# A change to a kernel

A Trainium2 kernel in raw Bass. Each change is traced through the code before it is run; then its result is given, and at the end why.

## The inputs

From the reference program:

~~~python
kernel_name = 'mk_audio_tower_d1_tok_audfeat1024_r4_a91889'
~~~

The reference program's inputs, by name, type and shape:

~~~text
x: float32 [64, 125, 256]
L0_tok_h0: float32 [8]
L0_attn_Wq: float32 [256, 256]
L0_attn_bq: float32 [256]
L0_attn_Wk: float32 [256, 256]
L0_attn_bk: float32 [256]
L0_attn_Wv: float32 [256, 256]
L0_attn_bv: float32 [256]
L0_attn_Wo: float32 [256, 256]
L0_attn_bo: float32 [256]
L0_ffn_w_router: float32 [256, 8]
L0_ffn_w1: float32 [8, 256, 1024]
L0_ffn_b1: float32 [8, 1024]
L0_ffn_w2: float32 [8, 1024, 256]
L0_ffn_b2: float32 [8, 256]
~~~

## The kernel

This version passes the check below. Parts that the changes do not touch are left out, as marked.

~~~python
import concourse.bass as bass
from concourse import mybir
from contextlib import ExitStack
B, N_IN, D = 64, 125, 256
TAPS = 8
N_MID = (N_IN + TAPS - 1) // 2
T = (N_MID + TAPS - 1) // 2
PAD1 = (2 * (N_MID - 1) - N_IN + TAPS) // 2
PAD2 = (2 * (T - 1) - N_MID + TAPS) // 2
HEADS = 16
HD = D // HEADS
NB = 3
P = NB * T
GROUPS = -(-B // NB)
PAIRS = GROUPS // 2
LAST_BATCHES = B - NB * (GROUPS - 1)
QH = 4
QUADS = HEADS // QH
QW = QH * P
VW = HD + 1
KC = D // 128
E, K, HID = 8, 2, 1024
HC = HID // 128
TOKENS = B * T
CAP = int(1.5 * 4 * 512 * K / E)
TILE = 128
REGION = TOKENS + TILE
ROW = D + 2
SPILL = E * REGION
MAXT = TOKENS // TILE
PAD_ROW = GROUPS * P
OUT_ROWS = PAD_ROW + TILE
EPS = 1e-5
FAR = -1e30
def audio_tower(nc, x, h0, wq, bq, wk, bk, wv, bv, wo, bo, w_router, w1, b1, w2, b2, out):
    fp32, f32r, i32, u32 = mybir.dt.float32, mybir.dt.float32r, mybir.dt.int32, mybir.dt.uint32
    ALU = mybir.AluOpType
    ACT = mybir.ActivationFunctionType
    X = mybir.AxisListType.X
    ds = bass.ds
    ctx = ExitStack()
    with ctx:
        def sb(name, shape, dt=fp32):
            return ctx.enter_context(nc.sbuf_tensor(name, shape, dt))
        def sem(name):
            return ctx.enter_context(nc.semaphore(name))
        def wait(eng, semaphore, value):
            if not (isinstance(value, int) and value <= 0):
                eng.wait_ge(semaphore, value)
        passed = sem("passed")
        def stand(eng):
            eng.sem_inc(passed, 1)
        dispatch = nc.dram_tensor("dispatch", (SPILL + K * TILE, ROW), fp32).ap()
# ... lines 54 to 59 left out
        bv_bc = sb("bv_bc", [P, D])
# ... lines 61 to 65 left out
        wo_sb = sb("wo_sb", [128, KC, D])
        wr_sb = sb("wr_sb", [128, KC, E])
        ident = sb("ident", [128, 128])
        before = sb("before", [P, P])
# ... lines 70 to 98 left out
        h_sb = sb("h_sb", [P, 2, D])
        hbo = sb("hbo", [P, 2, D])
        stats = sb("stats", [P, 6])
        mv = sb("mv", [P, 2])
        var_eps = sb("var_eps", [P, 1])
        rstd = sb("rstd", [P, 1])
        xn = sb("xn", [P, D])
        xT = sb("xT", [128, KC, P])
        qT = sb("qT", [128, 2, KC, P])
        kT = sb("kT", [128, 2, 2, KC, P])
        va = sb("va", [P, 2, HEADS, VW])
        sc = sb("sc", [P, 2, QH, P])
        neg_mx = sb("neg_mx", [P, 2, QH])
        pr = sb("pr", [P, 2, QH, P])
        prT = sb("prT", [P, 2, QH, P])
        rden = sb("rden", [P, HEADS])
        cx = sb("cx", [P, HEADS, HD])
        cxT = sb("cxT", [128, KC, P])
        h2 = sb("h2", [P, 2, D])
        stats2 = sb("stats2", [P, 6])
        mv2 = sb("mv2", [P, 2])
        var_eps2 = sb("var_eps2", [P, 1])
        rstd2 = sb("rstd2", [P, 1])
# ... lines 122 to 169 left out
        banks = [ctx.enter_context(nc.psum_tensor(f"bank{i}", [128, 512], fp32)) for i in range(8)]
        ps_scores, ps_probT = banks[0:2], banks[2:4]
        ps_ctx, ps_qk, ps_xv, ps_tail = banks[4:8]
        ps_hidden, ps_y, ps_xT = banks[0:4], banks[4], banks[5]
        const_loaded, proj_loaded, b2_loaded = sem("const_loaded"), sem("proj_loaded"), sem("b2_loaded")
# ... lines 175 to 179 left out
        vec_mm, setup_done = sem("vec_mm"), sem("setup_done")
        h_mm, h_done, hbo_done = sem("h_mm"), sem("h_done"), sem("hbo_done")
        mv_done, rstd_done = sem("mv_done"), sem("rstd_done")
        xn_done, xT_mm, xT_done = sem("xn_done"), sem("xT_mm"), sem("xT_done")
        k_mm, qv_mm, k_done, q_done, v_done = sem("k_mm"), sem("qv_mm"), sem("k_done"), sem("q_done"), sem("v_done")
        s_mm, sc_done, mx_done = sem("s_mm"), sem("sc_done"), sem("mx_done")
        pr_done, prT_mm, prT_done, av_mm = sem("pr_done"), sem("prT_mm"), sem("prT_done"), sem("av_mm")
        cx_done = sem("cx_done")
        cxT_mm, cxT_done, wo_mm, h2_done = sem("cxT_mm"), sem("cxT_done"), sem("wo_mm"), sem("h2_done")
        mv2_done, rstd2_done = sem("mv2_done"), sem("rstd2_done")
        h2_stored = [sem("h2_stored0"), sem("h2_stored1")]
        row0_done, row1_done, x2T_mm, x2T_done = sem("row0_done"), sem("row1_done"), sem("x2T_mm"), sem("x2T_done")
        lg_mm, top_done, hot_done, rank_mm = sem("lg_mm"), sem("top_done"), sem("hot_done"), sem("rank_mm")
        gexp_done, rank_read, dest_done = sem("gexp_done"), sem("rank_read"), sem("dest_done")
        scattered = [sem("scattered0"), sem("scattered1")]
        tables_done, pads_scattered = sem("tables_done"), sem("pads_scattered")
# ... lines 196 to 201 left out
        ONE = 1
        act_b1 = sem("act_b1")
        def head(q, i):
            return 8 * (i // 2) + 2 * q + i % 2
        def num(g):
            return 2 * g[0] + g[1]
        def after(g):
            return (g[0], 1) if g[1] == 0 else (g[0] + 1, 0)
        def ahead_of(g):
            return (g[0] - 1, 1) if g[1] == 0 else (g[0], 0)
        def over_groups(eng, step):
            for r in (0, 1):
                step((0, r), r == 1, True)
            with eng.Fori(1, PAIRS - 1) as pair:
                for r in (0, 1):
                    step((pair, r), True, True)
            for r in (0, 1):
                step((PAIRS - 1, r), True, r == 0)
        def is_last(g):
            return isinstance(g[0], int) and num(g) == GROUPS - 1
        def load_table(eng, table, index):
            return eng.value_load(table[0:1, ds(index, 1)] if not isinstance(index, int)
                                  else table[0:1, index:index + 1], min_val=0, max_val=E * REGION)
        block = ctx.enter_context(nc.Block())
        @block.sync
        def _(sp):
            sp.dma_start(h0_bc[:, :], h0.partition_broadcast(128)).then_inc(const_loaded, 16)
            x_v = x.rearrange("b n d -> n b d")
            def load_x(g):
                dst = x_sb[:, g[1], :].rearrange("n (b d) -> n b d", b=NB)
                if is_last(g):
                    sp.dma_start(dst[:, 0:LAST_BATCHES, :], x_v[:, B - LAST_BATCHES:B, :]).then_inc(x_loaded[g[1]], 16)
                    sp.dma_start(dst[:, LAST_BATCHES:NB, :], x_v[:, 0:NB - LAST_BATCHES, :]).then_inc(x_loaded[g[1]], 16)
                else:
                    sp.dma_start(dst, x_v[:, ds(NB * num(g), NB), :]).then_inc(x_loaded[g[1]], 16)
# ... lines 237 to 240 left out
            load_x((0, 1))
            sp.dma_start(wo_sb[:, :, :], wo.rearrange("(c p) n -> p c n", p=128)).then_inc(proj_loaded, 16)
            sp.dma_start(wr_sb[:, :, :], w_router.rearrange("(c p) n -> p c n", p=128)).then_inc(proj_loaded, 16)
            sp.dma_start(st1[:, :, :], w1[0, :, :].rearrange("(c p) n -> p c n", p=128)).then_inc(stage0_loaded, 16)
# ... lines 245 to 247 left out
            def store_h2(g):
                sp.wait_ge(h2_done, num(g) + 1)
                sp.dma_start(out[ds(P * num(g), P), :], h2[:, g[1], :]).then_inc(h2_stored[g[1]], 16)
            def step(g, earlier, later):
                if not (isinstance(g[0], int) and num(g) + 2 >= GROUPS):
                    sp.wait_ge(h_mm, num(g) + 1)
                    load_x((g[0] + 1, g[1]))
                if earlier:
                    store_h2(ahead_of(g))
# ... lines 257 to 287 left out
        def _(pool):
# ... lines 289 to 297 left out
            pool.iota(experts_i[:, :], pattern=[[1, E]], base=0, channel_multiplier=0)
            pool.iota(steps_i[:, :], pattern=[[TILE, MAXT]], base=0, channel_multiplier=0).then_inc(iotas_made, 1)
            pool.memset(before[:, :], 1.0).then_inc(pool_order, 1)
            pool.memset(ones[:, :], 1.0)
            pool.memset(eps[:, :], EPS)
            pool.memset(minus_half[:, :], -0.5)
            pool.memset(va[:, :, :, :].rearrange("p a h v -> p (a h v)"), 1.0)
            pool.memset(pad_rows[:, :], 0.0).then_inc(masks_made, 1)
            pool.wait_ge(pool_order, 2)
            pool.affine_select(out=before[:, :], in_=before[:, :], compare_op=ALU.is_gt, fill=0.0, base=0,
                               pattern=[[1, P]], channel_multiplier=-1).then_inc(masks_made, 1)
            grid = score_bias[:, :, :].rearrange("p h (b k) -> p h b k", b=NB)
            pool.wait_ge(bias_scaled, 1)
            pool.affine_select(out=grid, in_=grid, compare_op=ALU.is_ge, fill=FAR, base=0,
                               pattern=[[0, HEADS], [-T, NB], [0, T]], channel_multiplier=1).then_inc(pool_order, 1)
            pool.wait_ge(pool_order, 3)
            pool.affine_select(out=grid, in_=grid, compare_op=ALU.is_ge, fill=FAR, base=T - 1,
                               pattern=[[0, HEADS], [T, NB], [0, T]], channel_multiplier=-1).then_inc(bias_masked, 1)
            def bias_rows(g):
                n = num(g)
                pool.wait_ge(h_done, n + 1)
                wait(pool, h2_done, n - 1)
                pool.tensor_tensor(hbo[:, g[1], :], h_sb[:, g[1], :], bo_bc[:, :], ALU.add).then_inc(hbo_done, 1)
            def root(g, of, m, v, r, var_ready, ready):
                pool.wait_ge(var_ready, num(g) + 1)
                pool.tensor_tensor(v[:, :], m[:, 1:2], eps[:, :], ALU.add).then_inc(of, 1)
                pool.wait_ge(of, num(g) + 1)
                pool.tensor_tensor(r[:, :], v[:, :], minus_half[:, :], ALU.pow).then_inc(ready, 1)
            var1, var2 = sem("var1"), sem("var2")
            def root1(g):
                root(g, var1, mv, var_eps, rstd, mv_done, rstd_done)
            def root2(g):
                root(g, var2, mv2, var_eps2, rstd2, mv2_done, rstd2_done)
# ... lines 331 to 333 left out
            def split(slot, e):
                if isinstance(e, int) and e == 0:
                    pool.wait_ge(stage0_loaded, 32)
                else:
                    pool.wait_ge(stage_loaded, 32 * e)
                stand(pool)
                pool.tensor_copy(w1h[:, slot, :, :], st1[:, :, :]).then_inc(pool_order, 1)
                pool.tensor_copy(w2h[:, slot, :, :], st2[:, :, :]).then_inc(pool_order, 1)
                pool.wait_ge(pool_order, 3 + 2 * e + 1)
                pool.tensor_tensor(w1l[:, slot, :, :], st1[:, :, :], w1h[:, slot, :, :].bitcast(fp32),
                                   ALU.subtract).then_inc(w1_split, 1)
                pool.wait_ge(pool_order, 3 + 2 * e + 2)
                pool.tensor_tensor(w2l[:, slot, :, :], st2[:, :, :], w2h[:, slot, :, :].bitcast(fp32),
                                   ALU.subtract).then_inc(w2_split, 1)
            def stage(e):
                pool.wait_ge(w1_split, e)
                stand(pool)
                pool.dma_start(st1[:, :, :], w1[ds(e, 1), :, :].rearrange("e (c p) n -> p (e c) n", p=128))\
                    .then_inc(stage_loaded, 16)
                pool.wait_ge(w2_split, e)
                stand(pool)
                pool.dma_start(st2[:, :, :], w2[ds(e, 1), :, :].rearrange("e (c p) n -> p (e c) n", p=128))\
                    .then_inc(stage_loaded, 16)
            split(0, 0)
            stage(1)
            def scatter(g):
                pool.wait_ge(dest_done, num(g) + 1)
                pool.wait_ge(row1_done, num(g) + 1)
                stand(pool)
                for k in range(K):
                    pool.indirect_dma_start(dispatch, bass.IndirectOffsetOnAxis(ap=dest[:, g[1], k:k + 1], axis=0),
                                            rows[:, g[1], k, :], None).then_inc(scattered[g[1]], 16)
            def step(g, earlier, later):
                if later:
                    root1(after(g))
                if earlier:
                    root2(ahead_of(g))
                if later:
                    bias_rows(after(g))
                if earlier:
                    scatter(ahead_of(g))
            over_groups(pool, step)
            root2((PAIRS - 1, 1))
            scatter((PAIRS - 1, 1))
            pool.wait_ge(tables_done, 1)
            for e in range(E):
# ... lines 380 to 384 left out
            def tiles(e):
                first_e = load_table(pool, first_i, e)
                last_e = load_table(pool, first_i, e + 1)
                with pool.Fori(first_e, last_e) as t:
                    pool.wait_ge(y_ready, ONE + t + 1)
                    stand(pool)
                    pool.indirect_dma_start(out, bass.IndirectOffsetOnAxis(ap=y_dest[:, 0:1], axis=0), y[:, :], None,
                                            compute_op=ALU.add).then_inc(y_added, 16)
                    pool.wait_ge(y_added, 16 * t + 16)
                    pool.sem_inc(y_free, 1)
            def split_next(e, slot):
                pool.wait_ge(y_mm, ONE + load_table(pool, first_i, e))
                split(slot, e + 1)
# ... lines 398 to 407 left out
        def _(act):
            act.dma_start(vec_rows[0:E * HC, :], b1.rearrange("e (j p) -> (e j) p", p=128)).then_inc(const_loaded, 16)
            act.dma_start(vec_rows[E * HC:E * HC + KC, :], bq.rearrange("(c p) -> c p", p=128)).then_inc(const_loaded, 16)
            act.dma_start(vec_rows[E * HC + KC:E * HC + 2 * KC, :], bk.rearrange("(c p) -> c p", p=128))\
                .then_inc(const_loaded, 16)
            act.dma_start(bv_bc[:, :], bv.partition_broadcast(P)).then_inc(const_loaded, 16)
            act.dma_start(bo_bc[:, :], bo.partition_broadcast(P)).then_inc(const_loaded, 16)
            def h_out(g):
                n = num(g)
                act.wait_ge(h_mm, n + 1)
                wait(act, hbo_done, n - 1)
                wait(act, xn_done, n - 1)
                act.activation(h_sb[:, g[1], :], ps_qk[0:P, 0:D], ACT.Copy).then_inc(h_done, 1)
            def xT_out(g):
                act.wait_ge(xT_mm, num(g) + 1)
                act.activation(xT[:, :, :].rearrange("p c n -> p (c n)"), ps_xv[:, 0:KC * P], ACT.Copy)\
                    .then_inc(xT_done, 1)
            def exp(g, q):
                n = QUADS * num(g) + q
                act.wait_ge(mx_done, n + 1)
                wait(act, prT_mm, n - 1)
                for i in range(QH):
                    last = act.activation(pr[:, q % 2, i, :], sc[:, q % 2, i, :], ACT.Exp,
                                          bias=neg_mx[:, q % 2, i:i + 1])
                last.then_inc(pr_done, 1)
            def keys_out(g):
                n = num(g)
                act.wait_ge(k_mm, n + 1)
                for c in range(KC):
                    for odd_head in (0, 1):
                        last = act.activation(kT[:, g[1], odd_head, c, :], ps_qk[:, c * P:(c + 1) * P], ACT.Identity,
                                              bias=bk_odd[:, odd_head, c:c + 1], scale=odd[:, odd_head:odd_head + 1])
                last.then_inc(k_done, 1)
            def second_row(g):
                act.wait_ge(row0_done, num(g) + 1)
                act.activation(rows[:, g[1], 1, 0:D], rows[:, g[1], 0, 0:D], ACT.Copy).then_inc(row1_done, 1)
            def probT_out(g, q):
                n = QUADS * num(g) + q
                act.wait_ge(prT_mm, n + 1)
                wait(act, av_mm, n - 1)
                act.activation(prT[:, q % 2, :, :].rearrange("p h k -> p (h k)"), ps_probT[q % 2][0:P, 0:QW], ACT.Copy)\
                    .then_inc(prT_done, 1)
            def ctxT_out(g):
                act.wait_ge(cxT_mm, num(g) + 1)
                act.activation(cxT[:, :, :].rearrange("p c n -> p (c n)"), ps_tail[:, 0:KC * P], ACT.Copy)\
                    .then_inc(cxT_done, 1)
            def x2T_out(g):
                act.wait_ge(x2T_mm, num(g) + 1)
                act.activation(x2T[:, :, :].rearrange("p c n -> p (c n)"), ps_tail[:, 0:KC * P], ACT.Copy)\
                    .then_inc(x2T_done, 1)
            def gate_exp(g):
                act.wait_ge(top_done, num(g) + 1)
                act.activation(gexp[:, :], top[:, 0:K], ACT.Exp, bias=neg_top[:, 0:1],
                               accum_out=gsum[:, 0:1]).then_inc(gexp_done, 1)
            h_out((0, 0))
            xT_out((0, 0))
            act.wait_ge(setup_done, 1)
            keys_out((0, 0))
            def step(g, earlier, later):
                if earlier:
                    ctxT_out(ahead_of(g))
                exp(g, 0)
                if later:
                    h_out(after(g))
                probT_out(g, 0)
                exp(g, 1)
                probT_out(g, 1)
                exp(g, 2)
                if later:
                    xT_out(after(g))
                probT_out(g, 2)
                if earlier:
                    x2T_out(ahead_of(g))
                    second_row(ahead_of(g))
                exp(g, 3)
                if later:
                    keys_out(after(g))
                probT_out(g, 3)
                if earlier:
                    gate_exp(ahead_of(g))
            over_groups(act, step)
            g = (PAIRS - 1, 1)
            ctxT_out(g)
            x2T_out(g)
            second_row(g)
            gate_exp(g)
            act.wait_ge(tables_done, 1)
            def x_high(n):
                act.wait_ge(xr_mm, ONE + n)
                act.activation(xh[:, :, :].rearrange("p c n -> p (c n)"), ps_xT[:, 0:KC * TILE], ACT.Copy)\
                    .then_inc(xh_done, 1)
            act.sem_inc(hf_done, ONE)
            x_high(1)
            with act.Fori(0, E) as e:
                first_e = load_table(act, first_i, e)
                act.wait_ge(hf_done, ONE + 4 * first_e)
                act.activation(b1_cur[:, :], b1_cols[:, ds(HC * e, HC)], ACT.Copy).then_inc(act_b1, 1)
                act.wait_ge(act_b1, e + 1)
                last_e = load_table(act, first_i, e + 1)
# ... lines 507 to 516 left out
        def _(dve):
            done = [0]
            def link(ins):
                done[0] += 1
                ins.then_inc(dve_order, 1)
                dve.wait_ge(dve_order, done[0])
# ... lines 523 to 555 left out
            dve.wait_ge(masks_made, 3)
            dve.tensor_scalar(pad_rows[:, D:D + 1].bitcast(i32), part[:, :], float(PAD_ROW), None, ALU.add)
            dve.tensor_copy(token[:, :], part[:, :])
            link(dve.memset(count[:, :], 0.0))
# ... lines 560 to 563 left out
            dve.wait_ge(vec_mm, 1)
            link(dve.tensor_copy(vec_cols[:, :], ps_tail[:, 0:E * HC + 2 * KC]))
            for odd_head in (0, 1):
                last = dve.tensor_scalar(bk_odd[:, odd_head, :], bk_cols, odd[:, odd_head:odd_head + 1], None, ALU.mult)
            link(last)
            dve.sem_inc(setup_done, 1)
            per_group = [0]
            FIRST_STEP, WHOLE = 2, 13
            before_steps = [0]
            def base(g):
                return before_steps[0] + FIRST_STEP - WHOLE + WHOLE * num(g)
            def glink(ins, g):
                per_group[0] += 1
                ins.then_inc(dve_order, 1)
                dve.wait_ge(dve_order, base(g) + per_group[0])
            def moments1(g, at):
                dve.wait_ge(h_done, num(g) + 1)
                glink(dve.bn_stats(stats[:, :], h_sb[:, g[1], :]), at)
                stand(dve)
                dve.bn_aggr(mv[:, :], stats[:, :]).then_inc(mv_done, 1)
            def norm1(g):
                dve.wait_ge(rstd_done, num(g) + 1)
                wait(dve, xT_mm, num(g))
                dve.tensor_scalar(xn[:, :], h_sb[:, g[1], :], mv[:, 0:1], rstd[:, 0:1], ALU.subtract, ALU.mult)\
                    .then_inc(xn_done, 1)
            def queries_values_out(g):
                n = num(g)
                r = g[1]
                dve.wait_ge(qv_mm, n + 1)
                for c in range(KC):
                    last = dve.tensor_scalar(qT[:, r, c, :], ps_xv[:, D + c * P:D + (c + 1) * P], bq_cols[:, c:c + 1],
                                             float(HD) ** -0.5, ALU.add, ALU.mult)
                last.then_inc(q_done, 1)
                dve.tensor_tensor(va[:, r, :, 0:HD], ps_xv[0:P, 0:D].rearrange("p (h d) -> p h d", h=HEADS),
                                  bv_bc[:, :].rearrange("p (h d) -> p h d", h=HEADS), ALU.add).then_inc(v_done, 1)
            def scores(g, q):
                n = QUADS * num(g) + q
                dve.wait_ge(s_mm, n + 1)
                wait(dve, pr_done, n - 1)
                dve.tensor_tensor(sc[:, q % 2, :, :].rearrange("p h k -> p (h k)"), ps_scores[q % 2][0:P, 0:QW],
                                  score_bias[:, QH * q:QH * q + QH, :].rearrange("p h k -> p (h k)"), ALU.add)\
                    .then_inc(sc_done, 1)
                dve.wait_ge(sc_done, n + 1)
                dve.tensor_reduce(neg_mx[:, q % 2, :], sc[:, q % 2, :, :], X, ALU.max, negate=True).then_inc(mx_done, 1)
            def ctx_out(g):
                n = num(g)
                dve.wait_ge(av_mm, QUADS * n + QUADS)
                cv = ps_ctx[0:P, 0:HEADS * VW].rearrange("p (h v) -> p h v", h=HEADS)
                glink(dve.reciprocal(rden[:, :], cv[:, :, HD]), g)
                wait(dve, cxT_mm, n)
                dve.tensor_tensor(cx[:, :, :], cv[:, :, 0:HD], rden[:, :].unsqueeze(2).broadcast_to([P, HEADS, HD]),
                                  ALU.mult).then_inc(cx_done, 1)
            def moments2(g, at):
                n = num(g)
                r = g[1]
                dve.wait_ge(wo_mm, n + 1)
                dve.wait_ge(hbo_done, n + 1)
                wait(dve, h2_stored[r], 16 * g[0])
                wait(dve, scattered[r], 16 * K * g[0])
                dve.tensor_tensor(h2[:, r, :], ps_tail[0:P, 0:D], hbo[:, r, :], ALU.add).then_inc(h2_done, 1)
                dve.wait_ge(h2_done, n + 1)
                glink(dve.bn_stats(stats2[:, :], h2[:, r, :]), at)
                stand(dve)
                dve.bn_aggr(mv2[:, :], stats2[:, :]).then_inc(mv2_done, 1)
            def norm2(g):
                dve.wait_ge(rstd2_done, num(g) + 1)
                dve.tensor_scalar(rows[:, g[1], 0, 0:D], h2[:, g[1], :], mv2[:, 0:1], rstd2[:, 0:1],
                                  ALU.subtract, ALU.mult).then_inc(row0_done, 1)
            def choose(g, at):
                n = num(g)
                dve.wait_ge(lg_mm, n + 1)
                glink(dve.tensor_copy(lg[:, :], ps_tail[0:P, 256:256 + E]), at)
                stand(dve)
                glink(dve.max(top[:, :], lg[:, :]), at)
                dve.tensor_scalar(neg_top[:, :], top[:, 0:1], -1.0, None, ALU.mult).then_inc(top_done, 1)
                if not (isinstance(g[0], int) and n == 0):
                    dve.tensor_scalar(token[:, :], token[:, :], float(P), None, ALU.add)
                glink(dve.max_index(top_i[:, :], top[:, :], lg[:, :]), at)
                glink(dve.tensor_copy(choice[:, :], top_i[:, 0:K]), at)
                glink(dve.tensor_tensor(hot[:, :, :], experts[0:P, :].unsqueeze(1).broadcast_to([P, K, E]),
                                        choice[:, :].unsqueeze(2).broadcast_to([P, K, E]), ALU.is_equal), at)
                if is_last(g):
                    link_last(dve.tensor_scalar(hot[:, :, :], hot[:, :, :], live[0:P, 0:1], None, ALU.mult))
                dve.tensor_tensor(hot_any[:, :], hot[:, 0, :], hot[:, 1, :], ALU.add).then_inc(hot_done, 1)
            last_links = [0]
            last_order = sem("last_order")
            def link_last(ins):
                last_links[0] += 1
                ins.then_inc(last_order, 1)
                dve.wait_ge(last_order, last_links[0])
            def place(g, at):
                n = num(g)
                r = g[1]
                dve.wait_ge(rank_mm, n + 1)
                glink(dve.tensor_tensor(pos_all[:, :], ps_tail[0:P, 264:264 + E], count[0:P, :], ALU.add), at)
                dve.tensor_tensor(count[:, :], ps_tail[:, 272:272 + E], count[:, :], ALU.add).then_inc(rank_read, 1)
                glink(dve.tensor_tensor(pos_hot[:, :, :], hot[:, :, :], pos_all[:, :].unsqueeze(1).broadcast_to([P, K, E]),
                                        ALU.mult), at)
                glink(dve.tensor_reduce(pos[:, :], pos_hot[:, :, :], X, ALU.add), at)
                dve.wait_ge(gexp_done, n + 1)
                dve.reciprocal(grec[:, :], gsum[:, :])
                dve.tensor_scalar(keep[:, :], pos[:, :], float(CAP), None, ALU.is_lt)
                glink(dve.scalar_tensor_tensor(dest_f[:, :], choice[:, :], float(REGION), pos[:, :], ALU.mult, ALU.add), at)
                if is_last(g):
                    link_last(dve.tensor_scalar(dest_f[:, :], dest_f[:, :], live[0:P, 0:1], None, ALU.mult))
                    link_last(dve.tensor_scalar(keep[:, :], keep[:, :], live[0:P, 0:1], None, ALU.mult))
                    dve.tensor_scalar(neg_top[:, :], live[0:P, :], -1.0, 1.0, ALU.mult, ALU.add)
                    link_last(dve.tensor_scalar(gate[:, :], spill[0:P, :], 1.0, None, ALU.mult))
                    link_last(dve.tensor_scalar(gate[:, :], gate[:, :], neg_top[:, 0:1], None, ALU.mult))
                    link_last(dve.tensor_tensor(dest_f[:, :], dest_f[:, :], gate[:, :], ALU.add))
                dve.tensor_copy(dest[:, r, :], dest_f[:, :])
                glink(dve.tensor_scalar(gate[:, :], gexp[:, :], grec[:, 0:1], None, ALU.mult), at)
                dve.tensor_tensor(rows[:, r, :, D + 1], gate[:, :], keep[:, :], ALU.mult)
                for k in range(K):
                    last = dve.tensor_copy(rows[:, r, k, D:D + 1].bitcast(i32), token[0:P, :])
                last.then_inc(dest_done, 1)
            def norm1_first():
                g = (0, 0)
                dve.wait_ge(h_done, 1)
                link(dve.bn_stats(stats[:, :], h_sb[:, 0, :]))
                dve.bn_aggr(mv[:, :], stats[:, :]).then_inc(mv_done, 1)
                norm1(g)
                queries_values_out(g)
            norm1_first()
            before_steps[0] = done[0]
            def step(g, earlier, later):
                per_group[0] = 0 if earlier else WHOLE - FIRST_STEP
                scores(g, 0)
                scores(g, 1)
                if later:
                    moments1(after(g), g)
                scores(g, 2)
                if earlier:
                    moments2(ahead_of(g), g)
                if later:
                    norm1(after(g))
                scores(g, 3)
                if earlier:
                    norm2(ahead_of(g))
                if later:
                    queries_values_out(after(g))
                if earlier:
                    choose(ahead_of(g), g)
                ctx_out(g)
                if earlier:
                    place(ahead_of(g), g)
            over_groups(dve, step)
            g, at = (PAIRS - 1, 1), (PAIRS, 0)
            per_group[0] = -1
            moments2(g, at)
            norm2(g)
            choose(g, at)
            place(g, at)
            done[0] = base(at) + per_group[0]
            dve.wait_ge(rank_read, GROUPS)
            dve.tensor_tensor(pad_dest[:, :], count[:, :], region[:, :], ALU.add)
            link(dve.tensor_tensor(full[:, :, :], count[:, :].unsqueeze(2).broadcast_to([128, E, MAXT]),
                                   steps[:, :].unsqueeze(1).broadcast_to([128, E, MAXT]), ALU.is_gt))
            dve.tensor_scalar(pad_dest_i[:, :], pad_dest[:, :], part[:, 0:1], None, ALU.add)
# ... lines 723 to 731 left out
            def x_low(t):
                dve.wait_ge(xr_loaded, 16 * (t + 1))
                dve.tensor_copy(meta_next[:, :], xr[:, D:ROW]).then_inc(meta_taken, 1)
                dve.wait_ge(xh_done, t + 1)
                dve.tensor_tensor(xl[:, :, :].rearrange("p c n -> p (c n)"), ps_xT[:, 0:KC * TILE],
                                  xh[:, :, :].bitcast(fp32).rearrange("p c n -> p (c n)"), ALU.subtract).then_inc(xs_done, 1)
# ... lines 738 to 742 left out
            with dve.Fori(0, E) as e:
# ... lines 744 to 747 left out
                with dve.Fori(first_e, last_e) as t:
# ... lines 749 to 758 left out
                    dve.wait_ge(y_mm, ONE + t + 1)
                    dve.tensor_tensor(yb[:, :], ps_y[:, 0:D], b2_cur[:, :], ALU.add).then_inc(y_read, 1)
                    dve.wait_ge(y_free, ONE + t)
                    dve.wait_ge(y_read, ONE + t + 1)
                    dve.tensor_copy(y_dest[:, :], meta[:, 0:1].bitcast(i32))
                    dve.tensor_scalar(y[:, :], yb[:, :], meta[:, 1:2], None, ALU.mult).then_inc(y_ready, 1)
        @block.tensor
        def _(pe):
            def transposes(dst, src, rows_, cols):
                for c in range(KC):
                    last = pe.transpose(dst[:, c * cols:(c + 1) * cols], src[:, c * 128:(c + 1) * 128],
                                        ident[0:rows_, 0:rows_])
                return last
            pe.wait_ge(levels_made, 1)
            pe.matmul(ps_qk[0:N_IN, 0:T], level1[:, :], level2[:, :], start=True, stop=True).then_inc(wave_mm, 1)
            pe.wait_ge(masks_made, 4)
            pe.wait_ge(const_loaded, 16 * 6)
            n_vec = E * HC + 2 * KC
            pe.transpose(ps_tail[:, 0:n_vec], vec_rows[0:n_vec, :], ident[0:n_vec, 0:n_vec]).then_inc(vec_mm, 1)
            pe.wait_ge(wave_made, 1)
            def wavelet(g):
                r = g[1]
                pe.wait_ge(x_loaded[r], 16 * g[0] + (32 if is_last(g) else 16))
                wait(pe, k_done, num(g))
                for b in range(NB):
                    last = pe.matmul(ps_qk[0:P, 0:D], wave[:, b, :], x_sb[:, r, b * D:(b + 1) * D],
                                     start=(b == 0), stop=(b == NB - 1))
                last.then_inc(h_mm, 1)
            def norm_T(g):
                pe.wait_ge(xn_done, num(g) + 1)
                wait(pe, v_done, num(g))
                transposes(ps_xv, xn, P, P).then_inc(xT_mm, 1)
            def qkv(g):
                pe.wait_ge(xT_done, num(g) + 1)
                def projected(dst, w):
                    for m in range(KC):
                        for c in range(KC):
                            last = pe.matmul(dst[:, m * P:(m + 1) * P], w[:, c, m * 128:(m + 1) * 128], xT[:, c, :],
                                             start=(c == 0), stop=(c == KC - 1))
                    return last
                projected(ps_qk, wk_sb).then_inc(k_mm, 1)
                projected(ps_xv[:, D:D + KC * P], wq_sb)
                for c in range(KC):
                    last = pe.matmul(ps_xv[0:P, 0:D], xT[:, c, :], wv_sb[:, c, :], start=(c == 0), stop=(c == KC - 1))
                last.then_inc(qv_mm, 1)
            def scores(g, q):
                n = QUADS * num(g) + q
                if q == 0:
                    pe.wait_ge(k_done, num(g) + 1)
                    pe.wait_ge(q_done, num(g) + 1)
                wait(pe, sc_done, n - 1)
                at = slice(32 * q, 32 * q + 32)
                for i in range(QH):
                    c, odd_head = i // 2, i % 2
                    last = pe.matmul(ps_scores[q % 2][0:P, i * P:(i + 1) * P], qT[at, g[1], c, :],
                                     kT[at, g[1], odd_head, c, :], start=True, stop=True)
                last.then_inc(s_mm, 1)
            def prob_T(g, q):
                n = QUADS * num(g) + q
                pe.wait_ge(pr_done, n + 1)
                wait(pe, prT_done, n - 1)
                for i in range(QH):
                    last = pe.transpose(ps_probT[q % 2][0:P, i * P:(i + 1) * P], pr[:, q % 2, i, :], ident[0:P, 0:P])
                last.then_inc(prT_mm, 1)
            def values(g, q):
                n = QUADS * num(g) + q
                pe.wait_ge(prT_done, n + 1)
                if q == 0:
                    pe.wait_ge(v_done, num(g) + 1)
                    wait(pe, cx_done, num(g))
                for i in range(QH):
                    h = head(q, i)
                    last = pe.matmul(ps_ctx[0:P, h * VW:(h + 1) * VW], prT[:, q % 2, i, :], va[:, g[1], h, :],
                                     start=True, stop=True)
                last.then_inc(av_mm, 1)
            def ctx_T(g):
                pe.wait_ge(cx_done, num(g) + 1)
                wait(pe, rank_read, num(g))
                transposes(ps_tail, cx[:, :, :].rearrange("p h d -> p (h d)"), P, P).then_inc(cxT_mm, 1)
            def project(g):
                pe.wait_ge(cxT_done, num(g) + 1)
                for c in range(KC):
                    last = pe.matmul(ps_tail[0:P, 0:D], cxT[:, c, :], wo_sb[:, c, :], start=(c == 0), stop=(c == KC - 1))
                last.then_inc(wo_mm, 1)
            def norm2_T(g):
                pe.wait_ge(row0_done, num(g) + 1)
                transposes(ps_tail, rows[:, g[1], 0, :], P, P).then_inc(x2T_mm, 1)
            def route(g):
                pe.wait_ge(x2T_done, num(g) + 1)
                for c in range(KC):
                    last = pe.matmul(ps_tail[0:P, 256:256 + E], x2T[:, c, :], wr_sb[:, c, :], start=(c == 0), stop=(c == KC - 1))
                last.then_inc(lg_mm, 1)
            def rank(g):
                pe.wait_ge(hot_done, num(g) + 1)
                pe.matmul(ps_tail[0:P, 264:264 + E], before[:, :], hot_any[:, :], start=True, stop=True)
                pe.matmul(ps_tail[:, 272:272 + E], ones[:, :], hot_any[:, :], start=True, stop=True).then_inc(rank_mm, 1)
            pe.wait_ge(proj_loaded, 16 * 5)
            wavelet((0, 0))
            norm_T((0, 0))
            pe.wait_ge(setup_done, 1)
            qkv((0, 0))
            pe.wait_ge(bias_masked, 1)
            def step(g, earlier, later):
                if earlier:
                    ctx_T(ahead_of(g))
                scores(g, 0)
                scores(g, 1)
                if later:
                    wavelet(after(g))
                prob_T(g, 0)
                scores(g, 2)
                if earlier:
                    project(ahead_of(g))
                values(g, 0)
                prob_T(g, 1)
                scores(g, 3)
                values(g, 1)
                if later:
                    norm_T(after(g))
                prob_T(g, 2)
                if earlier:
                    norm2_T(ahead_of(g))
                values(g, 2)
                if later:
                    qkv(after(g))
                if earlier:
                    route(ahead_of(g))
                prob_T(g, 3)
                values(g, 3)
                if earlier:
                    rank(ahead_of(g))
            over_groups(pe, step)
            g = (PAIRS - 1, 1)
            ctx_T(g)
            project(g)
            norm2_T(g)
            route(g)
            rank(g)
            pe.wait_ge(tables_done, 1)
            def row_T(n):
                pe.wait_ge(xr_loaded, 16 * n)
                transposes(ps_xT, xr, TILE, TILE).then_inc(xr_mm, 1)
# ... lines 901 to 932 left out
_INS = ['x', 'L0_tok_h0', 'L0_attn_Wq', 'L0_attn_bq', 'L0_attn_Wk', 'L0_attn_bk', 'L0_attn_Wv', 'L0_attn_bv',
        'L0_attn_Wo', 'L0_attn_bo', 'L0_ffn_w_router', 'L0_ffn_w1', 'L0_ffn_b1', 'L0_ffn_w2', 'L0_ffn_b2']
def kernel(**inputs):
# ... lines 936 to 941 left out
    for name in _INS:
        a = _np.ascontiguousarray(inputs[name])
        arrays[f"in_{name}"] = a
        args.append(nc.dram_tensor(f"in_{name}", a.shape, _mybir.dt.from_np(a.dtype), kind="ExternalInput").ap())
    args.append(nc.dram_tensor("out_rows", (OUT_ROWS, D), _mybir.dt.float32, kind="ExternalOutput").ap())
# ... lines 947 to 950 left out
~~~

## The check

Each version is built for the chip and then run in the instruction-level simulator with its race detector on. The run must end, and the outputs must be finite and agree with the reference within bounds. A version can fail by a data race, a semaphore race, a deadlock, NaN or inf, wrong values, a read of memory that it has not written, or a refusal by the build. The simulator fills memory that was never written with NaN and refuses most reads of bytes that still belong to an earlier tile.

## Change 1, to the kernel above

~~~diff
--- before.py
+++ after.py
@@ -17,7 +17,7 @@
 QH = 4
 QUADS = HEADS // QH
 QW = QH * P
-VW = HD + 1
+HPAIRS = HEADS // 2
 KC = D // 128
 E, K, HID = 8, 2, 1024
 HC = HID // 128
@@ -106,13 +106,13 @@
         xT = sb("xT", [128, KC, P])
         qT = sb("qT", [128, 2, KC, P])
         kT = sb("kT", [128, 2, 2, KC, P])
-        va = sb("va", [P, 2, HEADS, VW])
+        va = sb("va", [P, 2, HPAIRS, 3, HD])
         sc = sb("sc", [P, 2, QH, P])
         neg_mx = sb("neg_mx", [P, 2, QH])
         pr = sb("pr", [P, 2, QH, P])
-        prT = sb("prT", [P, 2, QH, P])
-        rden = sb("rden", [P, HEADS])
-        cx = sb("cx", [P, HEADS, HD])
+        pr_sum = sb("pr_sum", [P, 2, QH])
+        rsum = sb("rsum", [P, 2, QH])
+        prT = sb("prT", [P, QUADS, QH, P])
         cxT = sb("cxT", [128, KC, P])
         h2 = sb("h2", [P, 2, D])
         stats2 = sb("stats2", [P, 6])
@@ -183,8 +183,8 @@
         xn_done, xT_mm, xT_done = sem("xn_done"), sem("xT_mm"), sem("xT_done")
         k_mm, qv_mm, k_done, q_done, v_done = sem("k_mm"), sem("qv_mm"), sem("k_done"), sem("q_done"), sem("v_done")
         s_mm, sc_done, mx_done = sem("s_mm"), sem("sc_done"), sem("mx_done")
-        pr_done, prT_mm, prT_done, av_mm = sem("pr_done"), sem("prT_mm"), sem("prT_done"), sem("av_mm")
-        cx_done = sem("cx_done")
+        rsum_done = sem("rsum_done")
+        exp_done, pr_done, prT_mm, prT_done = sem("exp_done"), sem("pr_done"), sem("prT_mm"), sem("prT_done")
         cxT_mm, cxT_done, wo_mm, h2_done = sem("cxT_mm"), sem("cxT_done"), sem("wo_mm"), sem("h2_done")
         mv2_done, rstd2_done = sem("mv2_done"), sem("rstd2_done")
         h2_stored = [sem("h2_stored0"), sem("h2_stored1")]
@@ -301,7 +301,7 @@
             pool.memset(ones[:, :], 1.0)
             pool.memset(eps[:, :], EPS)
             pool.memset(minus_half[:, :], -0.5)
-            pool.memset(va[:, :, :, :].rearrange("p a h v -> p (a h v)"), 1.0)
+            pool.memset(va[:, :, :, :, :].rearrange("p a h z v -> p (a h z v)"), 0.0)
             pool.memset(pad_rows[:, :], 0.0).then_inc(masks_made, 1)
             pool.wait_ge(pool_order, 2)
             pool.affine_select(out=before[:, :], in_=before[:, :], compare_op=ALU.is_gt, fill=0.0, base=0,
@@ -356,6 +356,12 @@
                     .then_inc(stage_loaded, 16)
             split(0, 0)
             stage(1)
+            def normalise(g, q):
+                n = QUADS * num(g) + q
+                pool.wait_ge(rsum_done, n + 1)
+                pool.tensor_tensor(pr[:, q % 2, :, :], pr[:, q % 2, :, :],
+                                   rsum[:, q % 2, :].unsqueeze(2).broadcast_to([P, QH, P]), ALU.mult)\
+                    .then_inc(pr_done, 1)
             def scatter(g):
                 pool.wait_ge(dest_done, num(g) + 1)
                 pool.wait_ge(row1_done, num(g) + 1)
@@ -364,12 +370,16 @@
                     pool.indirect_dma_start(dispatch, bass.IndirectOffsetOnAxis(ap=dest[:, g[1], k:k + 1], axis=0),
                                             rows[:, g[1], k, :], None).then_inc(scattered[g[1]], 16)
             def step(g, earlier, later):
+                normalise(g, 0)
                 if later:
                     root1(after(g))
                 if earlier:
                     root2(ahead_of(g))
+                normalise(g, 1)
+                normalise(g, 2)
                 if later:
                     bias_rows(after(g))
+                normalise(g, 3)
                 if earlier:
                     scatter(ahead_of(g))
             over_groups(pool, step)
@@ -428,8 +438,8 @@
                 wait(act, prT_mm, n - 1)
                 for i in range(QH):
                     last = act.activation(pr[:, q % 2, i, :], sc[:, q % 2, i, :], ACT.Exp,
-                                          bias=neg_mx[:, q % 2, i:i + 1])
-                last.then_inc(pr_done, 1)
+                                          bias=neg_mx[:, q % 2, i:i + 1], accum_out=pr_sum[:, q % 2, i:i + 1])
+                last.then_inc(exp_done, 1)
             def keys_out(g):
                 n = num(g)
                 act.wait_ge(k_mm, n + 1)
@@ -444,12 +454,12 @@
             def probT_out(g, q):
                 n = QUADS * num(g) + q
                 act.wait_ge(prT_mm, n + 1)
-                wait(act, av_mm, n - 1)
-                act.activation(prT[:, q % 2, :, :].rearrange("p h k -> p (h k)"), ps_probT[q % 2][0:P, 0:QW], ACT.Copy)\
+                wait(act, cxT_mm, num(g))
+                act.activation(prT[:, q, :, :].rearrange("p h k -> p (h k)"), ps_probT[q % 2][0:P, 0:QW], ACT.Copy)\
                     .then_inc(prT_done, 1)
             def ctxT_out(g):
                 act.wait_ge(cxT_mm, num(g) + 1)
-                act.activation(cxT[:, :, :].rearrange("p c n -> p (c n)"), ps_tail[:, 0:KC * P], ACT.Copy)\
+                act.activation(cxT[:, :, :].rearrange("p c n -> p (c n)"), ps_ctx[:, 0:KC * P], ACT.Copy)\
                     .then_inc(cxT_done, 1)
             def x2T_out(g):
                 act.wait_ge(x2T_mm, num(g) + 1)
@@ -467,19 +477,20 @@
                 if earlier:
                     ctxT_out(ahead_of(g))
                 exp(g, 0)
+                exp(g, 1)
                 if later:
                     h_out(after(g))
                 probT_out(g, 0)
-                exp(g, 1)
+                exp(g, 2)
                 probT_out(g, 1)
-                exp(g, 2)
                 if later:
                     xT_out(after(g))
+                exp(g, 3)
+                if earlier:
+                    x2T_out(ahead_of(g))
                 probT_out(g, 2)
                 if earlier:
-                    x2T_out(ahead_of(g))
                     second_row(ahead_of(g))
-                exp(g, 3)
                 if later:
                     keys_out(after(g))
                 probT_out(g, 3)
@@ -568,7 +579,7 @@
             link(last)
             dve.sem_inc(setup_done, 1)
             per_group = [0]
-            FIRST_STEP, WHOLE = 2, 13
+            FIRST_STEP, WHOLE = 1, 12
             before_steps = [0]
             def base(g):
                 return before_steps[0] + FIRST_STEP - WHOLE + WHOLE * num(g)
@@ -594,25 +605,26 @@
                     last = dve.tensor_scalar(qT[:, r, c, :], ps_xv[:, D + c * P:D + (c + 1) * P], bq_cols[:, c:c + 1],
                                              float(HD) ** -0.5, ALU.add, ALU.mult)
                 last.then_inc(q_done, 1)
-                dve.tensor_tensor(va[:, r, :, 0:HD], ps_xv[0:P, 0:D].rearrange("p (h d) -> p h d", h=HEADS),
-                                  bv_bc[:, :].rearrange("p (h d) -> p h d", h=HEADS), ALU.add).then_inc(v_done, 1)
+                for odd_head in (0, 1):
+                    last = dve.tensor_tensor(va[:, r, :, 2 * odd_head, :],
+                                             ps_xv[0:P, 0:D].rearrange("p (j o d) -> p j o d", o=2, d=HD)[:, :, odd_head, :],
+                                             bv_bc[:, :].rearrange("p (j o d) -> p j o d", o=2, d=HD)[:, :, odd_head, :],
+                                             ALU.add)
+                last.then_inc(v_done, 1)
             def scores(g, q):
                 n = QUADS * num(g) + q
                 dve.wait_ge(s_mm, n + 1)
-                wait(dve, pr_done, n - 1)
+                wait(dve, exp_done, n - 1)
                 dve.tensor_tensor(sc[:, q % 2, :, :].rearrange("p h k -> p (h k)"), ps_scores[q % 2][0:P, 0:QW],
                                   score_bias[:, QH * q:QH * q + QH, :].rearrange("p h k -> p (h k)"), ALU.add)\
                     .then_inc(sc_done, 1)
                 dve.wait_ge(sc_done, n + 1)
                 dve.tensor_reduce(neg_mx[:, q % 2, :], sc[:, q % 2, :, :], X, ALU.max, negate=True).then_inc(mx_done, 1)
-            def ctx_out(g):
-                n = num(g)
-                dve.wait_ge(av_mm, QUADS * n + QUADS)
-                cv = ps_ctx[0:P, 0:HEADS * VW].rearrange("p (h v) -> p h v", h=HEADS)
-                glink(dve.reciprocal(rden[:, :], cv[:, :, HD]), g)
-                wait(dve, cxT_mm, n)
-                dve.tensor_tensor(cx[:, :, :], cv[:, :, 0:HD], rden[:, :].unsqueeze(2).broadcast_to([P, HEADS, HD]),
-                                  ALU.mult).then_inc(cx_done, 1)
+            def sum_out(g, q):
+                n = QUADS * num(g) + q
+                dve.wait_ge(exp_done, n + 1)
+                wait(dve, pr_done, n - 1)
+                dve.reciprocal(rsum[:, q % 2, :], pr_sum[:, q % 2, :]).then_inc(rsum_done, 1)
             def moments2(g, at):
                 n = num(g)
                 r = g[1]
@@ -620,7 +632,7 @@
                 dve.wait_ge(hbo_done, n + 1)
                 wait(dve, h2_stored[r], 16 * g[0])
                 wait(dve, scattered[r], 16 * K * g[0])
-                dve.tensor_tensor(h2[:, r, :], ps_tail[0:P, 0:D], hbo[:, r, :], ALU.add).then_inc(h2_done, 1)
+                dve.tensor_tensor(h2[:, r, :], ps_ctx[0:P, D:2 * D], hbo[:, r, :], ALU.add).then_inc(h2_done, 1)
                 dve.wait_ge(h2_done, n + 1)
                 glink(dve.bn_stats(stats2[:, :], h2[:, r, :]), at)
                 stand(dve)
@@ -690,21 +702,24 @@
                 per_group[0] = 0 if earlier else WHOLE - FIRST_STEP
                 scores(g, 0)
                 scores(g, 1)
+                if earlier:
+                    moments2(ahead_of(g), g)
                 if later:
                     moments1(after(g), g)
+                sum_out(g, 0)
                 scores(g, 2)
-                if earlier:
-                    moments2(ahead_of(g), g)
                 if later:
                     norm1(after(g))
+                if earlier:
+                    norm2(ahead_of(g))
+                sum_out(g, 1)
                 scores(g, 3)
-                if earlier:
-                    norm2(ahead_of(g))
+                sum_out(g, 2)
+                if earlier:
+                    choose(ahead_of(g), g)
+                sum_out(g, 3)
                 if later:
                     queries_values_out(after(g))
-                if earlier:
-                    choose(ahead_of(g), g)
-                ctx_out(g)
                 if earlier:
                     place(ahead_of(g), g)
             over_groups(dve, step)
@@ -801,18 +816,19 @@
                 for c in range(KC):
                     last = pe.matmul(ps_xv[0:P, 0:D], xT[:, c, :], wv_sb[:, c, :], start=(c == 0), stop=(c == KC - 1))
                 last.then_inc(qv_mm, 1)
-            def scores(g, q):
-                n = QUADS * num(g) + q
-                if q == 0:
+            def scores(g, first_q):
+                n = QUADS * num(g) + first_q
+                if first_q == 0:
                     pe.wait_ge(k_done, num(g) + 1)
                     pe.wait_ge(q_done, num(g) + 1)
-                wait(pe, sc_done, n - 1)
-                at = slice(32 * q, 32 * q + 32)
+                wait(pe, sc_done, n)
                 for i in range(QH):
-                    c, odd_head = i // 2, i % 2
-                    last = pe.matmul(ps_scores[q % 2][0:P, i * P:(i + 1) * P], qT[at, g[1], c, :],
-                                     kT[at, g[1], odd_head, c, :], start=True, stop=True)
-                last.then_inc(s_mm, 1)
+                    for q in (first_q, first_q + 1):
+                        at = slice(32 * q, 32 * q + 32)
+                        last = pe.matmul(ps_scores[q % 2][0:P, i * P:(i + 1) * P], qT[at, g[1], i // 2, :],
+                                         kT[at, g[1], i % 2, i // 2, :], start=True, stop=True)
+                        if i == QH - 1:
+                            last.then_inc(s_mm, 1)
             def prob_T(g, q):
                 n = QUADS * num(g) + q
                 pe.wait_ge(pr_done, n + 1)
@@ -820,28 +836,27 @@
                 for i in range(QH):
                     last = pe.transpose(ps_probT[q % 2][0:P, i * P:(i + 1) * P], pr[:, q % 2, i, :], ident[0:P, 0:P])
                 last.then_inc(prT_mm, 1)
-            def values(g, q):
-                n = QUADS * num(g) + q
-                pe.wait_ge(prT_done, n + 1)
-                if q == 0:
-                    pe.wait_ge(v_done, num(g) + 1)
-                    wait(pe, cx_done, num(g))
-                for i in range(QH):
-                    h = head(q, i)
-                    last = pe.matmul(ps_ctx[0:P, h * VW:(h + 1) * VW], prT[:, q % 2, i, :], va[:, g[1], h, :],
-                                     start=True, stop=True)
-                last.then_inc(av_mm, 1)
-            def ctx_T(g):
-                pe.wait_ge(cx_done, num(g) + 1)
-                wait(pe, rank_read, num(g))
-                transposes(ps_tail, cx[:, :, :].rearrange("p h d -> p (h d)"), P, P).then_inc(cxT_mm, 1)
+            def values(g):
+                pe.wait_ge(prT_done, QUADS * num(g) + QUADS)
+                pe.wait_ge(v_done, num(g) + 1)
+                wait(pe, cxT_done, num(g))
+                wait(pe, h2_done, num(g))
+                for c in range(KC):
+                    for odd_head in (0, 1):
+                        for q in range(QUADS):
+                            last = pe.matmul(ps_ctx[32 * q:32 * q + 32, c * P:(c + 1) * P],
+                                             va[:, g[1], QUADS * c + q, odd_head:odd_head + 2, :]
+                                             .rearrange("p z d -> p (z d)"),
+                                             prT[:, q, 2 * c + odd_head, :], start=(odd_head == 0), stop=(odd_head == 1))
+                last.then_inc(cxT_mm, 1)
             def project(g):
                 pe.wait_ge(cxT_done, num(g) + 1)
                 for c in range(KC):
-                    last = pe.matmul(ps_tail[0:P, 0:D], cxT[:, c, :], wo_sb[:, c, :], start=(c == 0), stop=(c == KC - 1))
+                    last = pe.matmul(ps_ctx[0:P, D:2 * D], cxT[:, c, :], wo_sb[:, c, :], start=(c == 0), stop=(c == KC - 1))
                 last.then_inc(wo_mm, 1)
             def norm2_T(g):
                 pe.wait_ge(row0_done, num(g) + 1)
+                wait(pe, rank_read, num(g))
                 transposes(ps_tail, rows[:, g[1], 0, :], P, P).then_inc(x2T_mm, 1)
             def route(g):
                 pe.wait_ge(x2T_done, num(g) + 1)
@@ -859,37 +874,29 @@
             qkv((0, 0))
             pe.wait_ge(bias_masked, 1)
             def step(g, earlier, later):
-                if earlier:
-                    ctx_T(ahead_of(g))
                 scores(g, 0)
-                scores(g, 1)
+                if earlier:
+                    project(ahead_of(g))
                 if later:
                     wavelet(after(g))
                 prob_T(g, 0)
                 scores(g, 2)
-                if earlier:
-                    project(ahead_of(g))
-                values(g, 0)
                 prob_T(g, 1)
-                scores(g, 3)
-                values(g, 1)
                 if later:
                     norm_T(after(g))
+                if earlier:
+                    norm2_T(ahead_of(g))
                 prob_T(g, 2)
                 if earlier:
-                    norm2_T(ahead_of(g))
-                values(g, 2)
+                    route(ahead_of(g))
                 if later:
                     qkv(after(g))
-                if earlier:
-                    route(ahead_of(g))
                 prob_T(g, 3)
-                values(g, 3)
                 if earlier:
                     rank(ahead_of(g))
+                values(g)
             over_groups(pe, step)
             g = (PAIRS - 1, 1)
-            ctx_T(g)
             project(g)
             norm2_T(g)
             route(g)
~~~

### Trace

1. Hunks in diff order:
- `VW` goes and `HPAIRS` = 8 comes.
- `va` becomes [108, 2, 8, 3, 16]; `prT` gets 4 quad slots; `pr_sum` and `rsum` are new; `rden` and `cx` go.
- `exp_done` and `rsum_done` replace `av_mm` and `cx_done`.
- Pool fills `va` with 0.0 and gains `normalise`.
- ACT: `exp` gets `accum_out`; `probT_out` waits on `cxT_mm`; `ctxT_out` reads `ps_ctx`; the step is reordered.
- DVE: `WHOLE` = 12 and `FIRST_STEP` = 1; `va` is written in two halves; `sum_out` replaces `ctx_out`; `moments2` reads `ps_ctx[0:P, D:2*D]`; the step is reordered.
- PE: `scores` does two quads per call; `values` writes the transposed context; `ctx_T` goes; `project` targets `ps_ctx`; `norm2_T` takes the `rank_read` wait; the step is reordered.

2. Sizes. N_MID = 66, T = 36, P = 108, GROUPS = 22, PAIRS = 11, QW = 432. Per partition, `va` grows 4352 to 6144 bytes with both slots counted (2·16·17·4 = 4352; 2·8·3·16·4 = 6144), so +1792. `prT` gains 3456, `pr_sum` and `rsum` add 64, and `rden` and `cx` return 64 + 1024. Net growth is 4224 bytes. The full total cannot be formed because allocations are left out. The semaphore count is unchanged: two removed, two added.

3. Does the new `values` compute the same context? Score quad q, chunk c, odd o uses channels c·128 + 32q + 16o, which is head 8c + 2q + o. Its pair index is 4c + q, matching `QUADS * c + q`. For o = 0, the slice `0:2` is [V_even, 0]; for o = 1, the slice `1:3` is [0, V_odd]. `prT[:, q, 2*c + odd_head, :]` has keys on partitions and queries free, and i = 2c + o matches `scores`. Output rows 32q..32q+31 of columns c·108.. are therefore the transposed context, the layout `project` needs. The middle 16 columns come from the Pool fill of zeros; DVE writes only z = 0 and 2.

4. Do `start` flags erase partial sums? The Trainium skill, "PSUM — Partial Sum Buffer", states that on trn2 a first matmul clears bits over the bank in the written 32-partition quadrants. For c = 0 the four starts lie in four different quadrants; the four o = 1 matmuls then add. The c = 1 starts clear bits only after the c = 0 groups have closed, and data stays. `project` at columns 256..511 begins only after `cxT_done`. The flags hold. The tiles use whole contraction rows and column tiles 0/32/64/96. The same page allows different column tiles in one bank, so no PE conflict arises there.

5. Bank 4 (`ps_ctx`) between engines. PE writes, then ACT reads after `cxT_mm`, PE `project` waits on `cxT_done`, DVE reads after `wo_mm`. Next `values(g)` has `wait(pe, cxT_done, num(g))` and `wait(pe, h2_done, num(g))`, covering both readers of group g-1. For g = 0 both are skipped and there is no earlier reader. Columns 0..215 on all 128 partitions are written before the copy.

6. Bank 7 (`ps_tail`) lost the wait in `ctx_T`. Who now guards the reads of `place(g-1)`? `norm2_T` carries `wait(pe, rank_read, num(g))`. The increment sits on the second of `place`'s two reads, with the first linked before it. Route and rank keep `x2T_done` and `hot_done`. Closed.

7. `scores` on PE. `scores(g,0)` writes banks 0 and 1 and waits `sc_done` ≥ 4g, so the readers of items 4g-2 and 4g-1 are done. `scores(g,2)` waits 4g+2. `s_mm` rises first for the even quad and then the odd one. Could different row tiles share a bank? q = 0 and 2 use bank 0, but the `sc_done` wait lies between; q = 1 and 3 likewise in bank 1. The skill's TensorE page says MATMULs complete in program order, so 4g+1 means the even quad is whole.

8. The softmax chain, item n. `exp` waits `mx_done` n+1 and `prT_mm` n-1; it writes `pr` and `pr_sum`. `sum_out` waits `exp_done` n+1, and `pr_done` n-1 frees `rsum`. Pool waits `rsum_done` n+1, scales `pr` in place in SBUF, and raises `pr_done`. PE transposes after that. Can `exp(n)` overwrite `pr_sum` before reciprocal n-2 reads it? `prT_mm` n-1 follows `pr_done` of item n-2, which follows that reciprocal. No. DVE may rewrite `sc` once `exp_done` n-1 holds, which covers ACT's read of `sc` and `neg_mx`. `rsum` is per query row, so the scaling axis is right.

9. `prT` and `va` reuse. `probT_out` waits `cxT_mm` ≥ g, so `values(g-1)` has read all four slots. `va[r]` for g+1 is written after `qv_mm` of g+1, issued after `values(g-1)` in PE order. `v_done` is on the second DVE half, in a FIFO queue. DVE waited `masks_made` 3 at setup; that partly unseen count is unchanged.

10. DVE order counts. Links in a full step: moments2 1, moments1 1, choose 5, place 5, so 12. First step: `per_group` starts at 11, moments1 makes 12, and base = before - 11, so it waits before + 1. Step 1: base = before + 1, first link waits before + 2. A middle step advances 12. Step 21 lacks moments1 and ends at 11; the tail base(22) with `per_group` = -1 makes the next target base(22) + 0 = base(21) + 12. Exact.

11. Is there a cycle? Middle step g:
- PE scores 0,1; DVE adds; ACT exp 0,1 need only old `prT_mm`.
- `project(g-1)` needs `cxT_done`, first in ACT's step. DVE moments2 follows. `wavelet(g+1)` needs `k_done` g+1, from step g-1. `h_out` then feeds moments1.
- sum 0, Pool 0, prob_T 0, scores 2,3. Pool root1 and root2 follow both moments, which precede norm1 and norm2.
- sum 1, Pool 1, prob_T 1, norm_T, norm2_T. DVE scores 3 needs `exp_done` 4g+2; ACT exp 3 needs `prT_mm` 4g+2; both are met.
- ACT x2T_out comes after exp 3, and PE issues norm2_T before prob_T 2. sum 2 precedes choose, so prob_T 2 and route can run, then choose.
- sum 3 needs exp 3 and Pool item 1. Pool's `bias_rows(g+1)` needs `h_done` and `h2_done` g, both met, then item 3. qkv, prob_T 3, keys_out, probT 3, rank, values run; place gets `rank_mm` and `gexp_done`.

12. Ends. Step 0 has no earlier work; the waits of 0 drop out. Step 21 skips g+1. The tail does ctxT_out(21), project, moments2, norm2_T with `rank_read` 21, already raised by place(20) in step 21. `tables_done` lies behind the last DVE reads, and for ACT's reads PE has waited on `prT_done`, `k_done` and `cxT_done`, so banks 0..5 can be reused.

13. Reordered neighbours. `hbo[r]` for g+1 waits `h2_done` g, its last reader. `h_sb` waits `hbo_done` and `xn_done` g. `mv` is rewritten after norm1(g), which waited Pool's result. `cxT` is rewritten after `values(g)`, later on PE than `project(g-1)`. `rows[r]` stays behind `scattered`. All are ordered.

14. Operands. Pool touches only SBUF; each DVE op has one PSUM input; `accum_out` has the form already in `gate_exp`. Printed lines keep no use of `cx`, `rden`, `VW` or `av_mm`; left-out lines cannot be read.

15. No fault was found. The riskiest access is the four-quadrant accumulation in `ps_ctx` shared with `project`; the quadrant-wise flags and the waits on `cxT_done` and `h2_done` close it. A pass is forecast, with residual doubt over unseen space and builder rules for column tiles.

Verdict before the run: it passes the check (chance of passing: 86 in 100).

### Result

The version passed the check.

## Why change 1 passed

A near version deadlocked:

~~~text
DeadlockException: Deadlock detected!
simulate(): machine quiescent with 10 timeline(s) still parked — deadlock:
  Core 0: DVE waits for PL, PL waits for DVE.
  The program has branches, so an instruction said to be still to come may never run.
  Core 0: DVE is stuck at I-1442 (TensorScalarPtr, kernel.py:642): rstd2_done (Sem145) is 0 and must be >= 1. PL I-307 (TensorTensor, kernel.py:325) would add 1, but comes 2 instructions after I-303, where PL is stuck; 5 more instructions would add to it.
[cut]
~~~

From that version to this one:

~~~diff
--- before.py
+++ after.py
@@ -374,7 +374,7 @@
                 if later:
                     root1(after(g))
+                if earlier:
+                    root2(ahead_of(g))
                 normalise(g, 1)
-                if earlier:
-                    root2(ahead_of(g))
                 normalise(g, 2)
                 if later:
~~~

In a step with earlier work, DVE runs `norm2(ahead_of(g))`, which begins `dve.wait_ge(rstd2_done, num(g) + 1)`, before `sum_out(g, 1)`. Pool's `normalise(g, 1)` waits for `rsum_done`, raised by that same `sum_out(g, 1)`. Pool must therefore issue `root2(ahead_of(g))` before `normalise(g, 1)`. The passing step does so, and `moments2` stands before `norm2` on DVE, so `mv2_done` can arrive.

The near version puts `root2` behind `normalise(g, 1)`. In step (0, 1), `normalise(g, 1)` needs `rsum_done` 6, while DVE has made only five: four from group 0 and one from `sum_out(g, 0)`. The message shows DVE stuck with `rstd2_done` 0 where 1 is needed. PL I-307, which would raise it, comes after I-303, where PL is stuck. I-303 is likely the multiply of `normalise(g, 1)`; the message does not name its wait.

The deciding rule comes from the code: each engine's stream meets its waits in order, so an instruction behind an unmet wait cannot raise a semaphore. The message confirms the cycle DVE to PL to DVE. The near version was not run on a chip.

The trace in hindsight. The forecast was right. Step 11 decided it: "Pool root1 and root2 follow both moments, which precede norm1 and norm2", with sum 1 and Pool 1 placed after them.

Step 2 is false: "`va` grows 4352 to 6144 bytes" and "Net growth is 4224 bytes". 2·16·17·4 = 2176 and 2·8·3·16·4 = 3072, so `va` grows 896; 896 + 3456 + 64 - 1088 = 3328. The verdict is unaffected.

The other steps hold on recount. Steps 2, 9 and 14 touched left-out lines. The pass settles the open doubts over total space and builder rules for column tiles, as far as the build and simulator check them; on a chip, not run.

To carry over. When a per-tile helper engine is inserted into a chain it already serves for another task, compare both engines' issue orders: each result that the consumer waits for before its next signal must be issued by the helper before the wait for that signal.
